# A change to a kernel

A Trainium2 kernel in raw Bass. Each change is traced through the code before it is run; then its result is given, and at the end why.

## The inputs

From the reference program:

~~~python
kernel_name = 'mk_conv_preact_d2_conv_nchw64_r2_cadf5b'
~~~

The reference program's inputs, by name, type and shape:

~~~text
x: float32 [8, 32, 128, 128]
L0_conv_depthwise_weights: float32 [32, 1, 3, 3]
L0_conv_pointwise_weights: float32 [32, 32, 1, 1]
L0_conv_attention_weights: float32 [32, 32]
L0_conv_global_attention_weight: float32 [32, 32]
L1_conv_w_off: float32 [64, 32, 3, 3]
L1_conv_w_conv: float32 [32, 32, 3, 3]
L1_conv_b_conv: float32 [32]
~~~

## The kernel

This version passes the check below. Parts that the changes do not touch are left out, as marked.

~~~python
import concourse.bass as bass
from concourse import mybir
from contextlib import ExitStack
def deformable_preact_kernel(nc, x, dw_w, pw_w, att_w, glob_w, off_w, conv_w, conv_b, out):
    fp32 = mybir.dt.float32
    int32 = mybir.dt.int32
    ALU = mybir.AluOpType
    ACT = mybir.ActivationFunctionType
    AX = mybir.AxisListType.X
    NB, C, H, W = x.shape
    Q = C
    P = 4 * Q
    S = H // 2
    BL = H // 4
    WP = W + 2
    HQ, WQ = H // 2, W // 2
    WQP = WQ + 2
    KR = 8
    NK = HQ // KR
    NG = BL // 4
    CH = KR * WQ
    TAPS = 9
    EPS = 1e-5
# ... lines 24 to 32 stand in the diff
            return ctx.enter_context(nc.sbuf_tensor(name, shape, dt))
        def pb(name, shape):
# ... lines 35 to 42 stand in the diff
        row_wts = [sb(f"row_wts{n}", [P, 2, KR, WQ]) for n in range(2)]
        col_wts = [sb(f"col_wts{n}", [P, KR, 2, WQ]) for n in range(2)]
        dv = [sb(f"dv{n}", [P, KR + 1, WQ]) for n in range(2)]
# ... lines 46 to 49 left out
        side2 = sb("side2", [P, KR, 2, WQ])
        mapped = sb("mapped", [P, 4 * KR, WQ])
        w1_base = sb("w1_base", [P, 3, 2 * C])
        w1 = sb("w1", [P, 3, 2 * C])
        wo_base = sb("wo_base", [P, 3, P])
        wo = [sb(f"wo{n}", [P, 3, P]) for n in range(2)]
        w2_base = sb("w2_base", [P, 3, 2 * C])
        w2 = sb("w2", [P, 3, 2 * C])
        mean_x = sb("mean_x", [P, 1])
# ... lines 59 to 66 stand in the diff
        minus_one = sb("minus_one", [P, 1])
        newton = sb("newton", [Q, 1])
        bias_1 = sb("bias_1", [P, 1])
        bias_o = sb("bias_o", [P, 2])
        bias_2 = sb("bias_2", [P, 1])
        conv_b_col = sb("conv_b_col", [P, 1])
        far = [sb(f"far{n}", [P, NK]) for n in range(2)]
        far_image = sb("far_image", [P, NB])
# ... lines 75 to 101 left out
        mix_t = flat[:, 4030:4062]
        off_ps = [pb(f"off_ps{n}", [P, 2 * CH]) for n in range(2)]
        c1_ps = [pb(f"c1_ps{n}", [P, 4 * W]) for n in range(2)]
# ... lines 105 to 115 stand in the diff
        b1_summed = sem("b1_summed")
        bo_summed = sem("bo_summed")
        b2_summed = sem("b2_summed")
        b1_ready = sem("b1_ready")
        bo_ready = sem("bo_ready")
        b2_ready = sem("b2_ready")
        conv1_done = sem("conv1_done")
        x1_ready = sem("x1_ready")
        off_done = sem("off_done")
        off_used = sem("off_used")
        wts_ready = sem("wts_ready")
        maps_ready = sem("maps_ready")
        centre_ready = sem("centre_ready")
        mapped_ready = sem("mapped_ready")
        side_done = sem("side_done")
        conv2_done = sem("conv2_done")
        out_ready = sem("out_ready")
# ... lines 133 to 151 left out
        def _(sp):
            sp.dma_start(w_off_sb, off_w.rearrange("o c a b -> o (c a b)")).then_inc(s_load, DMA)
            sp.dma_start(w_conv_sb, conv_w.rearrange("o c a b -> o (c a b)")).then_inc(s_load, DMA)
            sp.dma_start(pw_sb, pw_w.rearrange("o c a b -> o (c a b)")).then_inc(s_load, DMA)
            sp.dma_start(soft_in[:, 0, :], att_w).then_inc(s_load, DMA)
            sp.dma_start(soft_in[:, 1, :], glob_w).then_inc(s_load, DMA)
            for j in range(4):
# ... lines 159 to 184 stand in the diff
                        lo = max(lo, 0) if hh == 0 else lo
                        hi = min(hi, HQ - 1) if hh == 1 else hi
                        c0, c1 = (0, WQ + 1) if wh == 0 else (WQ - 1, W)
                        d0 = 1 if wh == 0 else 0
                        q = 2 * wh + hh
                        for odd in range(2):
                            a = lo + (odd - lo) % 2
# ... lines 192 to 198 stand in the diff
                for wh in range(2):
                    for hh in range(2):
                        q = 2 * wh + hh
                        s = (HQ * hh + 2 * KR * dc) // 2
                        for odd in range(2):
                            sp.dma_start(map_pairs[Q + Q * odd:2 * Q + Q * odd, s:s + KR, 1 + WQ * wh:1 + WQ * wh + WQ],
                                         mapped[Q * q:Q * q + Q, base + odd:base + 2 * KR - 1 + odd:2, :])\
                              .then_inc(map_moved[dc], DMA)
                wait_apart(map_moved[dc], MAP_DMAS * DMA * i + 8 * DMA)
                for hh in range(2):
                    s = (HQ * hh + 2 * KR * dc) // 2
                    a = max(s, 1)
                    e = min(s + KR, S - 1)
                    sp.dma_start(map_pairs[3 * Q:P, a - 1:s + KR - 1, 1:W + 1],
# ... lines 213 to 280 stand in the diff
                    for k in range(NK):
                        for band in range(NS):
                            wait_apart(source_used, NK * NS * b + NS * k + band + 1)
                            for q in range(4):
                                for r in range(4):
                                    sp.dma_start(source[Q * q:Q * q + Q, r:BL:4, :],
                                                 x1_rows[0][Q * r:Q * r + Q, 8 * band:8 * band + 8, :])\
                                      .then_inc(source_loaded, DMA)
                        if k % 2 == 1:
# ... lines 290 to 299 stand in the diff
            pe.wait_ge(s_setup["dve"], 2)
            for t in range(TAPS):
# ... lines 302 to 306 left out
            nc.tensor.matmul(c1_ps[0][0:32, 0:32], soft_e[:, 1, :], ident[0:32, 0:32], start=True, stop=True)\
              .then_inc(s_setup["pe"], 1)
            pe.wait_ge(s_setup["dve"], 3)
# ... lines 310 to 322 stand in the diff
                for t in range(2):
                    for kx in range(3):
# ... lines 325 to 331 stand in the diff
                if m == 1:
# ... lines 333 to 339 stand in the diff
                for kx in range(3):
                    last = nc.tensor.matmul(c1_ps[0][:, 0:1], wo[par][:, kx, :], mean_1[par][:, :],
                                            start=(kx == 0), stop=(kx == 2))
                last.then_inc(bo_summed, 1)
            def conv2(i, n):
                if n == 0:
                    pe.wait_ge(b2_ready, i + 1)
                    pe.wait_ge(map_moved[0], MAP_DMAS * DMA * (i + 1))
                if n <= 2:
                    pe.wait_ge(map_moved[n + 1], MAP_DMAS * DMA * (i + 1))
                for m in range(*OUT_STEPS[n]):
                    if m >= 2:
                        pe.wait_ge(out_ready, 8 * i + m - 1)
                    conv_2rows(c2_ps[m % 2], w2, map_pairs, OUT_GROUPS[m]).then_inc(conv2_done, 1)
            def offsets(par, k):
                for n in range(2):
# ... lines 356 to 362 stand in the diff
                    if k == 0:
# ... lines 364 to 391 stand in the diff
                turn(2 * n + 1, 1, True, True)
                turn(2 * n + 2, 0, True, True)
            turn(NB - 1, 1, True, False)
# ... lines 395 to 399 left out
            pe.wait_ge(is_far_ready, 1)
            with pe.If(pe.value_load(is_far[0:1, 0:1], min_val=0, max_val=1) != 0):
# ... lines 402 to 408 stand in the diff
                        pe.wait_ge(halo_x1[half], 4 * DMA * (v + 1))
                    for k in range(NK):
                        pe.wait_ge(off_used, NK * v + k - 1)
                        offsets(0, k)
                    pe.wait_ge(w2_ready, v + 1)
                    pe.wait_ge(out_ready, 8 * v)
                    mean_sum(c2_ps[0], 0, w2, mean_1[0]).then_inc(b2_summed, 1)
# ... lines 416 to 418 left out
        def _(act):
            act.wait_ge(s_setup["dve"], 1)
            for a in range(2):
                nc.scalar.activation(soft_e[:, a, :], soft_in[:, a, :], ACT.Exp, bias=soft_m[:, a:a + 1],
                                     accum_out=soft_s[:, a:a + 1]).then_inc(s_setup["act"], 1)
            def x1_group(i, par, m, prev):
                g = m
                if m == 0:
                    act.wait_ge(b1_summed, i + 1)
# ... lines 428 to 434 stand in the diff
                                     c1_ps[m % 2][:, :].rearrange("p (b w) -> p b w", b=4),
                                     ACT.Identity, bias=bias_1[:, :]).then_inc(x1_ready, 1)
            def offset_biases(i):
                act.wait_ge(bo_summed, i + 1)
                src = c1_ps[0][:, 0:1]
# ... lines 440 to 445 stand in the diff
                    act.wait_ge(side_done, NK * i + k - 1)
                    act.wait_ge(centre_ready, NK * i + k - 1)
                dr = off_ps[k % 2][:, 0:2 * CH:2].rearrange("p (h w) -> p h w", h=KR)
                dc = off_ps[k % 2][:, 1:2 * CH:2].rearrange("p (h w) -> p h w", h=KR)
                n = k % 2
                act.activation(row_wts[n][:, 0, :, :], dr, ACT.Relu, bias=bias_o[:, 0:1])
# ... lines 452 to 457 stand in the diff
                act.activation(off_ps[n][:, :], off_ps[n][:, :], ACT.Relu, bias=minus_one[:, :],
                               accum_out=far[par][:, k:k + 1]).then_inc(off_used, 1)
            def clamp(i, part):
                act.wait_ge(quad_x1[part], 8 * DMA * (i + 1))
                lo, hi = (0, HQ // 2) if part == 0 else (HQ // 2, HQ + 2)
                dst, src = (0, 1) if part == 0 else (HQ + 1, HQ)
                for q in ((0, 2) if part == 0 else (1, 3)):
                    d0 = 1 - q // 2
                    act.activation(x1_quads[Q * q:Q * q + Q, dst, d0:d0 + WQ + 1],
                                   x1_quads[Q * q:Q * q + Q, src, d0:d0 + WQ + 1], ACT.Copy).then_inc(clamped, 1)
                act.wait_ge(clamped, 8 * i + 4 * part + 2)
                act.activation(x1_quads[0:64, lo:hi, 0:1], x1_quads[0:64, lo:hi, 1:2], ACT.Copy).then_inc(clamped, 1)
                act.activation(x1_quads[64:128, lo:hi, WQ + 1:WQ + 2], x1_quads[64:128, lo:hi, WQ:WQ + 1],
                               ACT.Copy).then_inc(clamped, 1)
# ... lines 472 to 487 stand in the diff
                turn(2 * n + 2, 0, True, True)
            turn(NB - 1, 1, True, False)
            act.wait_ge(is_far_ready, 1)
# ... lines 491 to 498 stand in the diff
                    for k in range(NK):
                        act.wait_ge(off_done, NK * v + k + 1)
                        act.wait_ge(mapped_ready, NK * v + k)
                        for a in range(2):
# ... lines 503 to 508 stand in the diff
            pool.memset(centre_tap[:, :], 0.0).then_inc(pool_step, 1)
            pool.memset(minus_one[:, :], -1.0)
            pool.memset(ones[:, :], 1.0)
            pool.wait_ge(pool_step, 2)
            pool.affine_select(out=ident, in_=ident, compare_op=ALU.not_equal, fill=1.0, base=0,
                               pattern=[[-1, 64]], channel_multiplier=1).then_inc(s_setup["pool"], 1)
            pool.affine_select(out=centre_tap[:, :], in_=centre_tap[:, :], compare_op=ALU.not_equal, fill=1.0,
                               base=-Q, pattern=[[-1, 2 * C]], channel_multiplier=1).then_inc(s_setup["pool"], 1)
            pool_base = 2
            def turn(i, prev):
                steps = [0]
                def step(ins):
                    steps[0] += 1
                    ins.then_inc(pool_step, 1)
                def settle(apart=False):
                    pool.wait_ge(pool_step, pool_base + POOL_STEPS * i + steps[0])
                    if apart:
                        pool.sem_inc(pool_step, 1)
                        steps[0] += 1
# ... lines 528 to 572 left out
        def _(dve):
            steps = [0]
            base = [0]
            def step(ins):
                steps[0] += 1
                return ins.then_inc(dve_step, 1)
            def settle(apart=False):
                dve.wait_ge(dve_step, base[0] + steps[0])
                if apart:
                    dve.sem_inc(dve_step, 1)
                    steps[0] += 1
# ... lines 584 to 590 left out
            dve.tensor_scalar(soft_m, soft_r, -1.0, None, ALU.mult).then_inc(s_setup["dve"], 1)
            dve.wait_ge(s_setup["act"], 2)
# ... lines 593 to 597 left out
            for r in range(4):
                step(dve.tensor_copy(att_rep[:, Q * r:Q * r + Q], soft_e[:, 0, :]))
# ... lines 600 to 606 stand in the diff
            dve.tensor_copy(pg, c1_ps[1][0:32, 0:32]).then_inc(s_setup["dve"], 1)
            dve.wait_ge(s_setup["pe"], 3)
            step(dve.tensor_copy(mix_t, c2_ps[0][:, 0:32]))
            settle()
            for rp in range(2):
                for ky in range(3):
# ... lines 613 to 619 left out
                        off_ps[0][p, 192 * ky:192 * ky + 192].rearrange("p (x c o) -> p x o c", x=3, o=2)))
                    step(dve.tensor_copy(w2_base[p, :, C * rp:C * rp + C],
# ... lines 622 to 632 stand in the diff
                    step(dve.tensor_copy(mean[Q * q:Q * q + Q, :], mv[:, 0:1]))
                settle()
                step(dve.tensor_scalar(rs[:, :].bitcast(int32), var_eps[:, :].bitcast(int32), -0.5,
                                       float(0x5f3759df), ALU.mult, ALU.add))
                for _ in range(4):
                    settle()
                    step(dve.tensor_scalar(newton[:, :], rs[:, :], rs[:, :], var_eps[:, :], ALU.mult, ALU.mult))
                    settle()
                    step(dve.tensor_scalar(newton[:, :], newton[:, :], -0.5, 1.5, ALU.mult, ALU.add))
                    settle()
                    step(dve.tensor_tensor(rs[:, :], rs[:, :], newton[:, :], ALU.mult))
                settle()
# ... lines 645 to 680 stand in the diff
            def prepare_conv2(i, par):
                pads(map_pairs, mean_1[par])
# ... lines 683 to 700 stand in the diff
                dve.wait_ge(wts_ready, NK * i + k + 1)
                def both_sides(rows):
                    a = rows
                    return bass.AP(tensor=a.tensor, offset=a.offset,
                                   ap=[list(a.ap[0]), list(a.ap[1]), [1, 2], [1, WQ]])
                def twice(w):
                    return bass.AP(tensor=w.tensor, offset=w.offset,
                                   ap=[list(w.ap[0]), list(w.ap[1]), [0, 2], [1, WQ]])
                step(dve.tensor_tensor(side[:, :, :, :], both_sides(dhv[n][:, 1:KR + 1, 0:WQ]),
# ... lines 710 to 723 stand in the diff
                if k >= 4:
                    dve.wait_ge(map_moved[k // 2 - 2], MAP_DMAS * DMA * (i + 1))
# ... lines 726 to 766 stand in the diff
                steps[0] = 0
                turn(i, par, prev, nxt)
# ... lines 769 to 776 left out
            dve.wait_ge(off_used, NK * NB)
            dve.reduce_max(far_image[:, NB - 1:NB], far[1][:, :], AX).then_inc(far_ready, 1)
# ... lines 779 to 790 left out
            def general_chunk(b, k):
# ... lines 792 to 805 left out
                for band in range(NS):
                    dve.wait_ge(source_loaded, 16 * DMA * (NK * NS * b + NS * k + band + 1))
                    step(dve.memset(dist[:, 0:1, 0:1], 0.0))
                    with dve.Fori(0, 32) as row:
# ... lines 810 to 823 left out
                        dve.tensor_tensor(total, total, term, ALU.add).then_inc(hat_step, 1)
                    dve.wait_ge(hat_step, (((b * NK + k) * NS + band) * 32 + 32) * (4 * W + 6) + 1)
                    dve.sem_inc(source_used, 1)
                dve.sem_inc(mapped_ready, 1)
            dve.wait_ge(is_far_ready, 1)
            with dve.If(dve.value_load(is_far[0:1, 0:1], min_val=0, max_val=1) != 0):
                dve.wait_ge(grid_ready, 9)
                dve.sem_inc(source_used, 1)
                dve.sem_inc(hat_step, 1)
                general_base = start + DVE_STEPS * NB
                with dve.Fori(0, NB) as b:
# ... lines 835 to 849 stand in the diff
_INS = ['x', 'L0_conv_depthwise_weights', 'L0_conv_pointwise_weights', 'L0_conv_attention_weights',
        'L0_conv_global_attention_weight', 'L1_conv_w_off', 'L1_conv_w_conv', 'L1_conv_b_conv']
# ... lines 852 to 869 left out
~~~

## The check

Each version is built for the chip and then run in the instruction-level simulator with its race detector on. The run must end, and the outputs must be finite and agree with the reference within bounds. A version can fail by a data race, a semaphore race, a deadlock, NaN or inf, wrong values, a read of memory that it has not written, or a refusal by the build. The simulator fills memory that was never written with NaN and refuses most reads of bytes that still belong to an earlier tile.

## Change 1, to the kernel above

~~~diff
--- before.py
+++ after.py
@@ -24,9 +24,12 @@
     DMA = 16
     MAP_DMAS = 12
     STORES = 4
-    OUT_GROUPS = [0, 1, 5, 2, 6, 3, 7, 4]
+    X_DMAS = [5, 4]
+    OUT_GROUPS = [0, 1, 5, 2, 3, 4, 6, 7]
     OUT_STEPS = [(0, 1), (1, 3), (3, 5), (5, 8)]
-    STORE_BLOCKS = [(0, 8), (8, 32)]
+    STORE_BLOCKS = [(0, 8), (8, 16), (16, 32)]
+    STORE_AFTER = [2, 5, 8]
+    CONV1_PLAN = [(0, 0), (0, 0), (0, 0), (0, 1), (1, 4), (4, 6), (6, 8), (8, 8)]
     ctx = ExitStack()
     with ctx:
         def sb(name, shape, dt=fp32):
@@ -35,8 +38,7 @@
             return ctx.enter_context(nc.psum_tensor(name, shape, fp32))
         def sem(name):
             return ctx.enter_context(nc.semaphore(name))
-        x_pairs = sb("x_pairs", [P, S + 1, WP])
-        x1_pairs = sb("x1_pairs", [P, S, WP])
+        pairs = [sb(f"pairs{n}", [P, S, WP]) for n in range(2)]
         map_pairs = sb("map_pairs", [P, S, WP])
         x1_rows = [sb(f"x1_rows{n}", [P, BL, W]) for n in range(2)]
         x1_quads = sb("x1_quads", [P, HQ + 2, WQP])
@@ -59,8 +61,9 @@
         mean_1 = [sb(f"mean_1{n}", [P, 1]) for n in range(2)]
         rstd_1 = [sb(f"rstd_1{n}", [P, 1]) for n in range(2)]
         rstd_x = sb("rstd_x", [P, 1])
-        stats = sb("stats", [P, 10, 6])
-        stats_c = side2[0:Q, 0:4, 0, 0:60].rearrange("p q (n s) -> p q n s", s=6)
+        stats_x = sb("stats_x", [P, NG, 6])
+        stats_1 = sb("stats_1", [P, NG, 6])
+        stats_c = side2[0:Q, 0:4, 0, 0:6 * NG].rearrange("p q (n s) -> p q n s", s=6)
         mv = sb("mv", [Q, 2])
         var_eps = sb("var_eps", [Q, 1])
         rs = sb("rs", [Q, 1])
@@ -105,11 +108,11 @@
         c2_ps = [pb(f"c2_ps{n}", [P, 4 * W]) for n in range(2)]
         s_load = sem("weights_loaded")
         s_setup = {e: sem(f"setup_{e}") for e in ("pool", "dve", "act", "pe")}
-        x_loaded = sem("x_loaded")
+        x_loaded = [sem(f"x_loaded{n}") for n in range(2)]
         halo_x1 = [sem(f"x1_pairs_loaded{n}") for n in range(2)]
         quad_x1 = [sem(f"x1_quads_loaded{n}") for n in range(2)]
         map_moved = [sem(f"map_moved{n}") for n in range(4)]
-        stored = [sem(f"stored{n}") for n in range(2)]
+        stored = [sem(f"stored{n}") for n in range(3)]
         w1_ready = sem("w1_ready")
         wo_ready = sem("wo_ready")
         w2_ready = sem("w2_ready")
@@ -159,26 +162,32 @@
                 sp.dma_start(dw_sb[Q * j:Q * j + Q, :], dw_w.rearrange("c o a b -> c (o a b)")).then_inc(s_load, DMA)
                 sp.dma_start(conv_b_col[Q * j:Q * j + Q, :],
                              conv_b.rearrange("(c o) -> c o", o=1)).then_inc(s_load, DMA)
-            def load_x(i):
+            def load_x(i, par, half):
+                base = half * S // 2
                 for j in range(4):
-                    lo, hi = (1 if j == 0 else 0), (S - 1 if j == 3 else S)
+                    lo, hi = base, base + S // 2
+                    if j == 0:
+                        lo = max(lo, 1)
+                    if j == 3:
+                        hi = min(hi, S - 1)
                     first = 2 * lo - 1 + j
                     rows = x[i, :, first:first + 2 * (hi - lo) - 1:2, :]
-                    sp.dma_start(x_pairs[Q * j:Q * j + Q, lo:hi, 1:W + 1], rows).then_inc(x_loaded, DMA)
-                sp.dma_start(x_pairs[0:Q, S:S + 1, 1:W + 1], x[i, :, H - 1:H, :]).then_inc(x_loaded, DMA)
+                    sp.dma_start(pairs[par][Q * j:Q * j + Q, lo:hi, 1:W + 1], rows).then_inc(x_loaded[half], DMA)
+                if half == 0:
+                    sp.dma_start(pairs[par][0:Q, 0:1, 1:W + 1], x[i, :, H - 1:H, :]).then_inc(x_loaded[half], DMA)
             def move_x1_pairs(par, half):
                 lo, hi = half * BL // 2, (half + 1) * BL // 2
                 for odd in range(2):
                     src, dst = (slice(0, 3 * Q), slice(Q, P)) if odd == 0 else (slice(Q, P), slice(0, 3 * Q))
-                    sp.dma_start(x1_pairs[dst, 2 * lo + odd:2 * hi - 1 + odd:2, 1:W + 1],
+                    sp.dma_start(pairs[par][dst, 2 * lo + odd:2 * hi - 1 + odd:2, 1:W + 1],
                                  x1_rows[par][src, lo:hi, :]).then_inc(halo_x1[half], DMA)
                 a = max(lo, 1)
-                sp.dma_start(x1_pairs[0:Q, 2 * a:2 * hi - 1:2, 1:W + 1],
+                sp.dma_start(pairs[par][0:Q, 2 * a:2 * hi - 1:2, 1:W + 1],
                              x1_rows[par][3 * Q:P, a - 1:hi - 1, :]).then_inc(halo_x1[half], DMA)
                 e = min(hi, BL - 1)
-                sp.dma_start(x1_pairs[3 * Q:P, 2 * lo + 1:2 * e:2, 1:W + 1],
+                sp.dma_start(pairs[par][3 * Q:P, 2 * lo + 1:2 * e:2, 1:W + 1],
                              x1_rows[par][0:Q, lo + 1:e + 1, :]).then_inc(halo_x1[half], DMA)
-            def move_x1_quads(half):
+            def move_x1_quads(par, half):
                 for wh in range(2):
                     for hh in range(2):
                         lo, hi = ((-1, HQ // 2 - 2) if half == 0 else (HQ // 2 - 1, HQ))
@@ -192,7 +201,7 @@
                             n = (hi - a) // 2 + 1
                             slot = (HQ * hh + a) // 2
                             sp.dma_start(x1_quads[Q * q:Q * q + Q, a + 1:a + 2 * n:2, d0:d0 + c1 - c0],
-                                         x1_pairs[Q + Q * odd:2 * Q + Q * odd, slot:slot + n, 1 + c0:1 + c1])\
+                                         pairs[par][Q + Q * odd:2 * Q + Q * odd, slot:slot + n, 1 + c0:1 + c1])\
                               .then_inc(quad_x1[half], DMA)
             def move_mapped(i, dc):
                 base = 2 * KR * (dc % 2)
@@ -213,68 +222,76 @@
                                  map_pairs[Q:2 * Q, a:s + KR, 1:W + 1]).then_inc(map_moved[dc], DMA)
                     sp.dma_start(map_pairs[0:Q, s + 1:e + 1, 1:W + 1],
                                  map_pairs[2 * Q:3 * Q, s:e, 1:W + 1]).then_inc(map_moved[dc], DMA)
-            def store(i, par, half):
-                b, e = STORE_BLOCKS[half]
+            def store(i, par, part):
+                b, e = STORE_BLOCKS[part]
                 image = out[i].rearrange("c (b r) w -> c b r w", r=4)
                 for r in range(4):
-                    sp.dma_start(image[:, b:e, r, :], x1_rows[par][Q * r:Q * r + Q, b:e, :]).then_inc(stored[half], DMA)
+                    sp.dma_start(image[:, b:e, r, :], x1_rows[par][Q * r:Q * r + Q, b:e, :]).then_inc(stored[part], DMA)
             def wait_apart(sem_, value):
                 sp.wait_ge(sem_, value)
                 sp.sem_inc(sp_step, 1)
-            def turn(i, par, prev, nxt):
+            def segment(i, par, prev, nxt):
                 if nxt:
-                    wait_apart(conv1_done, 8 * (i + 1))
-                    load_x(i + 1)
-                wait_apart(x1_ready, 8 * (i + 1))
+                    if prev:
+                        wait_apart(off_done, NK * (i - 1) + NK // 2)
+                    load_x(i + 1, 1 - par, 0)
                 if prev:
-                    wait_apart(off_done, NK * (i - 1) + NK // 2)
+                    wait_apart(mapped_ready, NK * (i - 1) + 4)
+                    move_mapped(i - 1, 1)
+                wait_apart(x1_ready, 8 * i + 5)
                 move_x1_pairs(par, 0)
-                if prev:
-                    wait_apart(off_done, NK * i)
+                wait_apart(x1_ready, 8 * i + 8)
                 move_x1_pairs(par, 1)
                 if prev:
                     wait_apart(centre_ready, NK * (i - 1) + NK // 2)
                 for half in range(2):
                     wait_apart(halo_x1[half], 4 * DMA * (i + 1))
-                move_x1_quads(0)
+                move_x1_quads(par, 0)
                 if prev:
-                    wait_apart(centre_ready, NK * i)
-                move_x1_quads(1)
+                    wait_apart(mapped_ready, NK * (i - 1) + 6)
+                    move_mapped(i - 1, 2)
+                if nxt:
+                    if prev:
+                        wait_apart(off_done, NK * i)
+                    load_x(i + 1, 1 - par, 1)
                 if prev:
                     wait_apart(mapped_ready, NK * i)
                     move_mapped(i - 1, 3)
-                    wait_apart(out_ready, 8 * (i - 1) + 2)
-                    store(i - 1, 1 - par, 0)
+                    wait_apart(centre_ready, NK * i)
+                move_x1_quads(par, 1)
+                if prev:
+                    for part in range(3):
+                        wait_apart(out_ready, 8 * (i - 1) + STORE_AFTER[part])
+                        store(i - 1, 1 - par, part)
                     wait_apart(conv2_done, 8 * i)
-                sp.wait_ge(s_setup["dve"], 5)
-                for dc in range(3):
-                    wait_apart(mapped_ready, NK * i + 2 * dc + 2)
-                    move_mapped(i, dc)
-                    if dc == 1 and prev:
-                        wait_apart(out_ready, 8 * i)
-                        store(i - 1, 1 - par, 1)
-            load_x(0)
-            turn(0, 0, False, True)
+                else:
+                    sp.wait_ge(s_setup["dve"], 5)
+                wait_apart(mapped_ready, NK * i + 2)
+                move_mapped(i, 0)
+            for half in range(2):
+                load_x(0, 0, half)
+            segment(0, 0, False, True)
             with sp.Fori(0, (NB - 2) // 2) as n:
-                turn(2 * n + 1, 1, True, True)
-                turn(2 * n + 2, 0, True, True)
-            turn(NB - 1, 1, True, False)
-            sp.wait_ge(mapped_ready, NK * NB)
-            move_mapped(NB - 1, 3)
-            sp.wait_ge(out_ready, 8 * (NB - 1) + 2)
-            store(NB - 1, 1, 0)
-            sp.wait_ge(out_ready, 8 * NB)
-            store(NB - 1, 1, 1)
-            for half in range(2):
-                sp.wait_ge(stored[half], STORES * DMA * NB)
+                segment(2 * n + 1, 1, True, True)
+                segment(2 * n + 2, 0, True, True)
+            segment(NB - 1, 1, True, False)
+            for dc in (1, 2, 3):
+                sp.wait_ge(mapped_ready, NK * (NB - 1) + 2 * dc + 2)
+                move_mapped(NB - 1, dc)
+            for part in range(3):
+                sp.wait_ge(out_ready, 8 * (NB - 1) + STORE_AFTER[part])
+                store(NB - 1, 1, part)
+            for part in range(3):
+                sp.wait_ge(stored[part], STORES * DMA * NB)
             sp.wait_ge(is_far_ready, 1)
             with sp.If(sp.value_load(is_far[0:1, 0:1], min_val=0, max_val=1) != 0):
                 with sp.Fori(0, NB) as b:
                     v = b + NB
                     wait_apart(conv1_done, 8 * v)
-                    load_x(b)
+                    wait_apart(off_done, NK * v)
+                    for half in range(2):
+                        load_x(b, 0, half)
                     wait_apart(x1_ready, 8 * v + 8)
-                    wait_apart(off_done, NK * v)
                     for half in range(2):
                         move_x1_pairs(0, half)
                     wait_apart(conv2_done, 8 * v)
@@ -290,10 +307,10 @@
                             wait_apart(mapped_ready, NK * v + k + 1)
                             move_mapped(v, k // 2)
                     wait_apart(out_ready, 8 * v + 8)
-                    for half in range(2):
-                        store(b, 0, half)
-                    for half in range(2):
-                        wait_apart(stored[half], STORES * DMA * (v + 1))
+                    for part in range(3):
+                        store(b, 0, part)
+                    for part in range(3):
+                        wait_apart(stored[part], STORES * DMA * (v + 1))
         @block.tensor
         def _(pe):
             pe.wait_ge(s_setup["pool"], 2)
@@ -310,13 +327,13 @@
             nc.tensor.matmul(c1_ps[1][0:32, 0:32], pw_sb, glob_t, start=True, stop=True).then_inc(s_setup["pe"], 1)
             pe.wait_ge(s_setup["dve"], 4)
             nc.tensor.matmul(c2_ps[0][:, 0:32], att_rep, pg, start=True, stop=True).then_inc(s_setup["pe"], 1)
-            def conv_2rows(bank, weights, pairs, g):
+            def conv_2rows(bank, weights, rows, g):
                 last = None
                 for kx in range(3):
                     for t in range(2):
                         s = 8 * g + t
                         last = nc.tensor.matmul(bank[64 * t:64 * t + 64, :], weights[:, kx, :],
-                                                pairs[:, s:s + 7:2, kx:kx + W], start=(kx == 0), stop=(kx == 2))
+                                                rows[:, s:s + 7:2, kx:kx + W], start=(kx == 0), stop=(kx == 2))
                 return last
             def mean_sum(bank, col, weights, mean):
                 last = None
@@ -325,7 +342,7 @@
                         last = nc.tensor.matmul(bank[64 * t:64 * t + 64, col:col + 1], weights[:, kx, :], mean[:, :],
                                                 start=(kx == 0), stop=(kx == 2))
                 return last
-            def conv1(i, m):
+            def conv1(i, par, m):
                 if m == 0:
                     pe.wait_ge(w1_ready, i + 1)
                     mean_sum(c1_ps[1], 0, w1, mean_x).then_inc(b1_summed, 1)
@@ -333,7 +350,7 @@
                     pe.wait_ge(b1_ready, i + 1)
                 if m >= 2:
                     pe.wait_ge(x1_ready, 8 * i + m - 1)
-                conv_2rows(c1_ps[m % 2], w1, x_pairs, m).then_inc(conv1_done, 1)
+                conv_2rows(c1_ps[m % 2], w1, pairs[par], m).then_inc(conv1_done, 1)
             def offsets_bias(i, par):
                 pe.wait_ge(wo_ready, i + 1)
                 pe.wait_ge(x1_ready, 8 * i + 8)
@@ -356,7 +373,7 @@
                     for kx in range(3):
                         s = KR * k + 4 * n
                         last = nc.tensor.matmul(off_ps[k % 2][:, CH * n:CH * n + CH], wo[par][:, kx, :],
-                                                x1_pairs[:, s:s + 4, kx:kx + W], start=(kx == 0), stop=(kx == 2))
+                                                pairs[par][:, s:s + 4, kx:kx + W], start=(kx == 0), stop=(kx == 2))
                 last.then_inc(off_done, 1)
             def turn(i, par, prev, nxt):
                 for k in range(NK):
@@ -364,28 +381,23 @@
                         pe.wait_ge(bo_ready, i + 1)
                     if k % 4 == 0:
                         pe.wait_ge(halo_x1[k // 4], 4 * DMA * (i + 1))
-                    if k >= 2:
-                        pe.wait_ge(off_used, NK * i + k - 1)
-                    elif prev:
+                    if prev or k >= 2:
                         pe.wait_ge(off_used, NK * i + k - 1)
                     offsets(par, k)
-                    if k == 0 and prev:
-                        conv2(i - 1, 1)
-                    if k == 2 and prev:
-                        conv2(i - 1, 2)
-                    if k == 3 and prev:
-                        conv2(i - 1, 3)
-                    if k == 6:
+                    if k in (0, 2, 3) and prev:
+                        conv2(i - 1, {0: 1, 2: 2, 3: 3}[k])
+                    if k == 5:
                         pe.wait_ge(w2_ready, i + 1)
                         mean_sum(c2_ps[0], 0, w2, mean_1[par]).then_inc(b2_summed, 1)
+                    if nxt:
+                        for m in range(*CONV1_PLAN[k]):
+                            conv1(i + 1, 1 - par, m)
+                    if k == 6:
                         conv2(i, 0)
-                    if 3 <= k <= 6 and nxt:
-                        conv1(i + 1, 2 * (k - 3))
-                        conv1(i + 1, 2 * (k - 3) + 1)
                 if nxt:
                     offsets_bias(i + 1, 1 - par)
             for m in range(NG):
-                conv1(0, m)
+                conv1(0, 0, m)
             offsets_bias(0, 0)
             turn(0, 0, False, True)
             with pe.Fori(0, (NB - 2) // 2) as n:
@@ -402,7 +414,7 @@
                 with pe.Fori(0, NB) as b:
                     v = b + NB
                     for m in range(NG):
-                        conv1(v, m)
+                        conv1(v, 0, m)
                     offsets_bias(v, 0)
                     pe.wait_ge(bo_ready, v + 1)
                     for half in range(2):
@@ -428,7 +440,7 @@
                     nc.scalar.activation(bias_1[:, :], c1_ps[1][:, 0:1], ACT.Identity, bias=mean_x[:, :],
                                          scale=-1.0).then_inc(b1_ready, 1)
                     act.wait_ge(b1_ready, i + 1)
-                if prev and m in (0, 2):
+                if prev and m in (0, 2, 4):
                     act.wait_ge(stored[m // 2], STORES * DMA * (i - 1))
                 act.wait_ge(conv1_done, 8 * i + m + 1)
                 nc.scalar.activation(x1_rows[par][:, 4 * g:4 * g + 4, :],
@@ -440,6 +452,10 @@
                 act.activation(bias_o[:, 0:1], src, ACT.Copy, scale=-1.0)
                 act.activation(bias_o[:, 1:2], src, ACT.Copy).then_inc(bo_ready, 1)
                 act.wait_ge(bo_ready, i + 1)
+            def conv2_bias(i):
+                act.wait_ge(b2_summed, i + 1)
+                act.activation(bias_2[:, :], c2_ps[0][:, 0:1], ACT.Identity, bias=conv_b_col[:, :],
+                               scale=-1.0).then_inc(b2_ready, 1)
             def weights(i, par, k, prev):
                 act.wait_ge(off_done, NK * i + k + 1)
                 if prev or k >= 2:
@@ -452,6 +468,8 @@
                 act.activation(row_wts[n][:, 1, :, :], dr, ACT.Relu, bias=bias_o[:, 1:2], scale=-1.0)
                 act.activation(col_wts[n][:, :, 0, :], dc, ACT.Relu, bias=bias_o[:, 1:2], scale=-1.0)
                 act.activation(col_wts[n][:, :, 1, :], dc, ACT.Relu, bias=bias_o[:, 0:1]).then_inc(wts_ready, 1)
+            def sum_far(i, par, k):
+                n = k % 2
                 act.wait_ge(wts_ready, NK * i + k + 1)
                 act.activation(off_ps[n][:, :], off_ps[n][:, :], ACT.Abs, bias=bias_o[:, 0:1]).then_inc(abs_ready, 1)
                 act.wait_ge(abs_ready, NK * i + k + 1)
@@ -472,16 +490,23 @@
             def turn(i, par, prev, nxt):
                 for k in range(NK):
                     weights(i, par, k, prev)
-                    if k in (0, 2):
-                        clamp(i, k // 2)
-                    if 3 <= k <= 6 and nxt:
-                        x1_group(i + 1, 1 - par, 2 * (k - 3), prev)
-                        x1_group(i + 1, 1 - par, 2 * (k - 3) + 1, prev)
+                    if k == 5:
+                        conv2_bias(i)
+                    groups = list(range(*CONV1_PLAN[k])) if nxt else []
+                    for m in groups[:1]:
+                        x1_group(i + 1, 1 - par, m, prev)
+                    sum_far(i, par, k)
+                    for m in groups[1:]:
+                        x1_group(i + 1, 1 - par, m, prev)
+                    if k == 2:
+                        clamp(i, 1)
                 if nxt:
                     offset_biases(i + 1)
+                    clamp(i + 1, 0)
             for m in range(NG):
                 x1_group(0, 0, m, False)
             offset_biases(0)
+            clamp(0, 0)
             turn(0, 0, False, True)
             with act.Fori(0, (NB - 2) // 2) as n:
                 turn(2 * n + 1, 1, True, True)
@@ -491,8 +516,8 @@
             with act.If(act.value_load(is_far[0:1, 0:1], min_val=0, max_val=1) != 0):
                 with act.Fori(0, NB) as b:
                     v = b + NB
-                    for half in range(2):
-                        act.wait_ge(stored[half], STORES * DMA * v)
+                    for part in range(3):
+                        act.wait_ge(stored[part], STORES * DMA * v)
                     for m in range(NG):
                         x1_group(v, 0, m, False)
                     offset_biases(v)
@@ -503,6 +528,8 @@
                             d = off_ps[k % 2][:, a:2 * CH:2].rearrange("p (h w) -> p h w", h=KR)
                             last = act.activation(coord[:, a, :, :], d, ACT.Identity, bias=bias_o[:, 0:1])
                         last.then_inc(off_used, 1)
+                        if k == 0:
+                            conv2_bias(v)
         @block.gpsimd
         def _(pool):
             pool.memset(ident, 0.0).then_inc(pool_step, 1)
@@ -600,7 +627,7 @@
             for w in (w1_base, wo_base, w2_base):
                 step(dve.memset(w[:, :, :], 0.0))
             settle()
-            dve.memset(x_pairs[0:Q, 0:1, :], 0.0).then_inc(s_setup["dve"], 1)
+            dve.sem_inc(s_setup["dve"], 1)
             dve.wait_ge(s_setup["pe"], 1)
             dve.tensor_copy(glob_t, c1_ps[0][0:32, 0:32]).then_inc(s_setup["dve"], 1)
             dve.wait_ge(s_setup["pe"], 2)
@@ -622,11 +649,11 @@
                                          off_ps[1][p, 96 * ky:96 * ky + 96].rearrange("p (x c) -> p x c", x=3)))
             settle()
             dve.sem_inc(s_setup["dve"], 1)
-            def norm(n_stats, mean, rstd):
+            def norm(stats, mean, rstd):
                 for q in range(4):
-                    step(dve.tensor_copy(stats_c[:, q, 0:n_stats, :], stats[Q * q:Q * q + Q, 0:n_stats, :]))
+                    step(dve.tensor_copy(stats_c[:, q, :, :], stats[Q * q:Q * q + Q, :, :]))
                 settle(apart=True)
-                step(dve.bn_aggr(mv[:, :], stats_c[:, :, 0:n_stats, :]))
+                step(dve.bn_aggr(mv[:, :], stats_c[:, :, :, :]))
                 settle()
                 step(dve.tensor_scalar(var_eps[:, :], mv[:, 1:2], EPS, None, ALU.add))
                 for q in range(4):
@@ -645,36 +672,29 @@
                 for q in range(4):
                     step(dve.tensor_copy(rstd[Q * q:Q * q + Q, :], rs[:, :]))
                 settle()
-            def pads(pairs, mean):
-                step(dve.tensor_copy(pairs[:, 0:S, 0:WP:WP - 1], mean[:, :].unsqueeze(2).broadcast_to([P, S, 2])))
-                step(dve.tensor_copy(pairs[0:Q, 0, 1:W + 1], mean[0:Q, :].broadcast_to([Q, W])))
-                step(dve.tensor_copy(pairs[3 * Q:P, S - 1, 1:W + 1], mean[3 * Q:P, :].broadcast_to([Q, W])))
-            def x_stats(i):
-                dve.wait_ge(x_loaded, 5 * DMA * (i + 1))
-                step(dve.bn_stats(stats[:, 0, :], x_pairs[:, 0, 1:W + 1]))
-                step(dve.bn_stats(stats[:, 1, :], x_pairs[:, 2:7:2, 1:W + 1]))
-                for g in range(1, NG):
-                    step(dve.bn_stats(stats[:, g + 1, :], x_pairs[:, 8 * g:8 * g + 7:2, 1:W + 1]))
-                settle()
-                step(dve.bn_stats(stats[0:Q, 0, :], x_pairs[0:Q, S, 1:W + 1]))
-                settle()
-                norm(NG + 1, mean_x, rstd_x)
-                pads(x_pairs, mean_x)
+            def pads(rows, mean):
+                step(dve.tensor_copy(rows[:, :, 0:WP:WP - 1], mean[:, :].unsqueeze(2).broadcast_to([P, S, 2])))
+                step(dve.tensor_copy(rows[0:Q, 0, 1:W + 1], mean[0:Q, :].broadcast_to([Q, W])))
+                step(dve.tensor_copy(rows[3 * Q:P, S - 1, 1:W + 1], mean[3 * Q:P, :].broadcast_to([Q, W])))
+            def x_stats(i, par, half):
+                dve.wait_ge(x_loaded[half], X_DMAS[half] * DMA * (i + 1))
+                for g in range(NG // 2 * half, NG // 2 * (half + 1)):
+                    step(dve.bn_stats(stats_x[:, g, :], pairs[par][:, 8 * g:8 * g + 7:2, 1:W + 1]))
+            def x_norm(par):
+                settle()
+                norm(stats_x, mean_x, rstd_x)
+                pads(pairs[par], mean_x)
                 step(dve.tensor_scalar(w1[:, :, :], w1_base[:, :, :], rstd_x[:, :], None, ALU.mult))
                 settle()
                 dve.tensor_tensor(w1[:, 1, :], w1[:, 1, :], centre_tap[:, :], ALU.add).then_inc(w1_ready, 1)
             def x1_stats(i, par, m):
                 g = m
                 dve.wait_ge(x1_ready, 8 * i + m + 1)
-                step(dve.bn_stats(stats[:, m, :], x1_rows[par][:, 4 * g:4 * g + 4, :]))
-            def x1_norm(i, par):
-                settle()
-                norm(NG, mean_1[par], rstd_1[par])
-                if isinstance(i, int) and i == 0:
-                    pass
-                else:
-                    dve.wait_ge(off_done, NK * i)
-                pads(x1_pairs, mean_1[par])
+                step(dve.bn_stats(stats_1[:, m, :], x1_rows[par][:, 4 * g:4 * g + 4, :]))
+            def x1_norm(par):
+                settle()
+                norm(stats_1, mean_1[par], rstd_1[par])
+                pads(pairs[par], mean_1[par])
                 settle()
                 dve.tensor_scalar(wo[par][:, :, :], wo_base[:, :, :], rstd_1[par][:, :], None, ALU.mult)\
                    .then_inc(wo_ready, 1)
@@ -683,18 +703,19 @@
                 settle()
                 dve.tensor_scalar(w2[:, :, :], w2_base[:, :, :], rstd_1[par][:, :], None, ALU.mult)\
                    .then_inc(w2_ready, 1)
-            def conv2_bias(i):
-                dve.wait_ge(b2_summed, i + 1)
-                dve.tensor_tensor(bias_2[:, :], conv_b_col[:, :], c2_ps[0][:, 0:1], ALU.subtract).then_inc(b2_ready, 1)
-                dve.wait_ge(b2_ready, i + 1)
+            def add_group(i, par, m):
+                g = OUT_GROUPS[m]
+                rows = x1_rows[par][:, 4 * g:4 * g + 4, :]
+                dve.wait_ge(conv2_done, 8 * i + m + 1)
+                dve.scalar_tensor_tensor(rows, c2_ps[m % 2][:, :].rearrange("p (b w) -> p b w", b=4), bias_2[:, :],
+                                         rows, ALU.add, ALU.add).then_inc(out_ready, 1)
             def add_conv2(i, par, n):
                 for m in range(*OUT_STEPS[n]):
-                    g = OUT_GROUPS[m]
-                    rows = x1_rows[par][:, 4 * g:4 * g + 4, :]
-                    dve.wait_ge(conv2_done, 8 * i + m + 1)
-                    dve.scalar_tensor_tensor(rows, c2_ps[m % 2][:, :].rearrange("p (b w) -> p b w", b=4), bias_2[:, :],
-                                             rows, ALU.add, ALU.add).then_inc(out_ready, 1)
-            def deform(i, k):
+                    add_group(i, par, m)
+            def deform(i, k, between):
+                def other():
+                    if between:
+                        between.pop(0)()
                 n = k % 2
                 dve.wait_ge(mapped_ready, NK * i + k)
                 dve.wait_ge(maps_ready, NK * i + k + 1)
@@ -710,14 +731,18 @@
                                        twice(row_wts[n][:, 0, :, :]), ALU.mult))
                 step(dve.tensor_tensor(side2[:, :, :, :], both_sides(dhv[n][:, 0:KR, 0:WQ]),
                                        twice(row_wts[n][:, 1, :, :]), ALU.mult))
+                other()
                 settle()
                 step(dve.tensor_tensor(side[:, :, :, :], side[:, :, :, :], side2[:, :, :, :], ALU.subtract))
+                other()
                 settle()
                 step(dve.tensor_tensor(side[:, :, :, :], side[:, :, :, :], both_sides(dh[n][:, 1:KR + 1, 0:WQ]),
                                        ALU.add))
+                other()
                 settle()
                 dve.tensor_tensor(side[:, :, :, :], side[:, :, :, :], col_wts[n][:, :, :, :], ALU.mult)\
                    .then_inc(side_done, 1)
+                other()
                 dve.wait_ge(side_done, NK * i + k + 1)
                 dve.wait_ge(centre_ready, NK * i + k + 1)
                 ring = mapped[:, KR * (k % 4):KR * (k % 4) + KR, :]
@@ -726,41 +751,47 @@
                 elif not (isinstance(i, int) and i == 0):
                     dve.wait_ge(map_moved[k // 2 + 2], MAP_DMAS * DMA * i)
                 step(dve.tensor_tensor(ring, centre[n][:, :, :], side[:, :, 0, :], ALU.subtract))
+                other()
                 settle()
                 dve.tensor_tensor(ring, ring, side[:, :, 1, :], ALU.add).then_inc(mapped_ready, 1)
+                while between:
+                    other()
             def turn(i, par, prev, nxt):
-                for k in range(NK):
-                    if k == 0 and nxt:
-                        x_stats(i + 1)
-                    if k == 1 and prev:
-                        add_conv2(i - 1, 1 - par, 1)
-                    if k == 2 and prev:
-                        dve.wait_ge(off_used, NK * i)
-                        step(dve.reduce_max(far_image[:, bass.ds(i - 1, 1)], far[1 - par][:, :], AX))
-                    if k == 3 and prev:
-                        add_conv2(i - 1, 1 - par, 2)
-                    if k == 4:
-                        if prev:
-                            add_conv2(i - 1, 1 - par, 3)
-                        prepare_conv2(i, par)
-                    if k >= 4 and nxt:
-                        x1_stats(i + 1, 1 - par, 2 * (k - 4))
-                        x1_stats(i + 1, 1 - par, 2 * (k - 4) + 1)
-                    if k == 6:
-                        conv2_bias(i)
-                    if k == 7:
-                        add_conv2(i, par, 0)
-                        if nxt:
-                            x1_norm(i + 1, 1 - par)
-                    deform(i, k)
+                def adds(n):
+                    return [lambda m=m: add_group(i - 1, 1 - par, m) for m in range(*OUT_STEPS[n])] if prev else []
+                def stats(m):
+                    return [lambda m=m: x1_stats(i + 1, 1 - par, m)] if nxt else []
+                if nxt:
+                    x_stats(i + 1, 1 - par, 0)
+                deform(i, 0, adds(1))
+                if nxt:
+                    x_stats(i + 1, 1 - par, 1)
+                    x_norm(1 - par)
+                deform(i, 1, [])
+                if prev:
+                    dve.wait_ge(off_used, NK * i)
+                    step(dve.reduce_max(far_image[:, bass.ds(i - 1, 1)], far[1 - par][:, :], AX))
+                deform(i, 2, adds(2))
+                deform(i, 3, adds(3))
+                prepare_conv2(i, par)
+                deform(i, 4, stats(0) + stats(1) + stats(2))
+                deform(i, 5, stats(3) + stats(4) + stats(5))
+                if nxt:
+                    x1_stats(i + 1, 1 - par, 6)
+                    x1_stats(i + 1, 1 - par, 7)
+                    x1_norm(1 - par)
+                deform(i, 6, [])
+                deform(i, 7, [lambda: add_group(i, par, 0)])
             def fill(upto):
                 assert steps[0] <= upto, (steps[0], upto)
                 if steps[0] < upto:
                     dve.sem_inc(dve_step, upto - steps[0])
-            x_stats(0)
+            for half in range(2):
+                x_stats(0, 0, half)
+            x_norm(0)
             for m in range(NG):
                 x1_stats(0, 0, m)
-            x1_norm(0, 0)
+            x1_norm(0)
             start = steps[0]
             def counted_turn(i, par, prev, nxt):
                 base[0] = start + DVE_STEPS * i
@@ -835,15 +866,16 @@
                     v = b + NB
                     base[0] = general_base + GENERAL_STEPS * b
                     steps[0] = 0
-                    x_stats(v)
+                    for half in range(2):
+                        x_stats(v, 0, half)
+                    x_norm(0)
                     for m in range(NG):
                         x1_stats(v, 0, m)
-                    x1_norm(v, 0)
+                    x1_norm(0)
                     dve.wait_ge(out_ready, 8 * v)
                     prepare_conv2(v, 0)
                     for k in range(NK):
                         general_chunk(b, k)
-                    conv2_bias(v)
                     for n in range(4):
                         add_conv2(v, 0, n)
                     fill(GENERAL_STEPS)
~~~

### Trace

1. The diff, hunk by hunk.
 - Constants: `X_DMAS`, a new `OUT_GROUPS`, three `STORE_BLOCKS`, `STORE_AFTER`, `CONV1_PLAN`.
 - Buffers: `x_pairs` and `x1_pairs` become `pairs[0..1]`; `stats` becomes `stats_x` and `stats_1`.
 - Semaphores: `x_loaded` becomes two, one per half; `stored` becomes three.
 - SP: `load_x(i, par, half)`; `turn` becomes `segment` with reordered waits; the tail and the general branch are changed.
 - PE: conv1 reads `pairs[par]`; the order inside `turn` changes; the mean sum moves to k=5.
 - ACT: takes over `conv2_bias`; `sum_far` is split from `weights`; `clamp(i+1, 0)` moves to the end of a turn; the general branch gains `conv2_bias(v)`.
 - DVE: the x statistics are split in halves; adds and statistics are fed between the steps of `deform`.

2. Shapes. `STORE_BLOCKS` ends at 32, so BL=32, H=128, S=64, HQ=64, NK=8 and NG=8. `stats_c` takes 6·8=48 of 64 columns. Space falls slightly: 129 slots of pairs become 128, and the statistics grow from 60 to 96 floats. Nothing there.

3. Statistics coverage. Even slots with j=0..3 hold rows -1..126; the fifth DMA puts row H-1 into `pairs[par][0:Q, 0:1]`, where row -1 would be. All 128 rows are counted with equal weights. `pads` overwrites that slot after `x_norm`'s settles. The values are sound.

4. Does `move_x1_pairs(par, 0)` overwrite x that conv1 still needs? It writes slots 0..31, which belong to conv1 groups 0..3. It waits `wait_apart(x1_ready, 8 * i + 5)`; ACT's fifth group itself waited on `conv1_done` 8i+5. Its source rows reach 16, which is in group 4. The wait covers both.

5. Output order. `OUT_GROUPS` 0 | 1,5 | 2,3 | 4,6,7 against `map_moved`: group 5 needs moves 0, 1 and 2, and step 1 waits for move 2; groups 2 and 3 wait for move 3. Stores after 2, 5 and 8 adds cover groups 0-1, 2-3 and 4-7. ACT waits on `stored[m // 2]` at m=0, 2, 4, which are rows 0, 8 and 16. These match.

6. Could the middle turn deadlock? At k=3 PE does offsets 3, conv2 m=5..7, then conv1 0. m=7 needs the add of m=5, inside `deform(i, 3)`, which needs only weights(3). At k=5 ACT's `conv2_bias` needs PE's mean sum, which needs `w2_ready`; that is set after `deform(i, 3)`. conv2(i, 0) at k=6 needs `map_moved[1]`, issued by the next segment after `mapped_ready` 8i+4. Each wait points backwards.

7. `bias_2` is now written by ACT. The adds of the previous image read it; ACT's write follows `b2_summed`, PE's `w2_ready` wait, and DVE's `prepare_conv2` placed after those adds. DVE's next read follows `conv2_done`, which follows PE's `b2_ready` wait. Closed.

8. `x_loaded` in the loop. Image i+2's half 0 is loaded in segment i+1. SP has by then waited `mapped_ready` 8i+2, and DVE did `x_stats(i + 1, 1 - par, 0)` before `deform(i, 0)`. So the earlier wait is over before new increments start. The steady state is ordered.

9. First trip. The prologue is `for half in range(2): load_x(0, 0, half)`, then `segment(0, 0, False, True)`. Its first lines are `if nxt:`, `if prev: wait_apart(...)` and `load_x(i + 1, 1 - par, 0)`. With prev False the wait is not emitted, so SP issues `load_x(1, 1, 0)` straight after `load_x(0, 0, 1)`. Its first wait is the later `x1_ready` 5.
 Increments then outstanding on `x_loaded[0]`: 5·16=80 from image 0 and 80 from image 1, ten DMAs with no wait between them. DVE's first x wait is `dve.wait_ge(x_loaded[half], X_DMAS[half] * DMA * (i + 1))`, which is 80.

10. Does anything keep image 1's increments behind that wait? The old `turn` had `wait_apart(conv1_done, 8 * (i + 1))` before `load_x(i + 1)`; for i=0 that followed DVE's wait through `w1_ready`. That line is removed, and nothing replaces it when prev is False. Queue order does not help: the Trainium skill's DMA page says that two DMAs in flight on one semaphore can fill each other's count, because engines finish independently and completion is not FIFO per issuing engine. So 80 can be met by a mix, and DVE may read `pairs[0]` before image 0 has landed. Half 1 escapes: `load_x(1, 1, 1)` comes after SP's `x1_ready` waits, which follow DVE's half-1 wait.

11. Another place: segment 1 loads image 2 into `pairs[0]` slots 0..31 after `off_done` 4. `move_x1_quads(0, 1)` read slots 15..32 there. For i≥1, `conv2_done` leads back through ACT's `clamp(i, 1)`. For i=0 the printed waits (`mapped_ready` 2, `off_done` 4) do not reach that clamp; Pool's waits are left out. A possible data race, much later in the run.

12. The general branch. ACT calls `conv2_bias(v)` at k=0 and waits for `b2_summed`, but PE sums only after all eight offsets, and its offsets(0, 3) waits `off_used` 8v+2 while ACT has given only 8v+1. That hangs if `is_far` is nonzero. The branch depends on the data and comes after the main run.

13. Ranking. The shared `x_loaded[0]` is met first, at DVE's first x wait, independent of data: the wait for 80 can be satisfied by image 1's increments. The unordered read of `pairs[0]` is its consequence. The forecast is a semaphore race; the later quads read and the hang in the general branch come behind it.

Verdict before the run: it fails with a semaphore race (chance of passing: 5 in 100).

### Result

The version failed with a semaphore race.

~~~text
SemaphoreRace: DVE (I-4222) waits for semaphore $105 x_loaded0 >= 80, which can be met by SP (I-65) (incremented it to 16), SP (I-66) (incremented it to 32), SP (I-67) (incremented it to 48), SP (I-68) (incremented it to 64), SP (I-69) (incremented it to 80) and also by SP (I-74) (incremented it to 96), SP (I-75) (incremented it to 112), SP (I-76) (incremented it to 128), SP (I-77) (incremented it to 144), SP (I-78) (incremented it to 160): on hardware the wait may pass after either.
~~~

## Trying a fix

Steps 9 and 10 found it: DVE's `x_loaded0 >= 80` counts SP I-65 to I-69, image 0, yet I-74 to I-78, image 1, can fill it. The first trip's load must follow that wait; `w1_ready` proves it. The same segment entry also needs step 11's quads guard, and step 12's `conv2_bias(v)` must move.

~~~diff
--- before.py
+++ after.py
@@ -235,4 +235,7 @@
                     if prev:
                         wait_apart(off_done, NK * (i - 1) + NK // 2)
+                        wait_apart(quad_x1[1], 8 * DMA * i)
+                    else:
+                        wait_apart(w1_ready, i + 1)
                     load_x(i + 1, 1 - par, 0)
                 if prev:
@@ -529,5 +532,5 @@
                             last = act.activation(coord[:, a, :, :], d, ACT.Identity, bias=bias_o[:, 0:1])
                         last.then_inc(off_used, 1)
-                        if k == 0:
+                        if k == NK - 1:
                             conv2_bias(v)
         @block.gpsimd
~~~

DVE raises `w1_ready` after both x waits of image 0, so image 1's increments come after them. `quad_x1[1] >= 128 * i` counts DMAs that SP issued one segment earlier, so it cannot block on later work, and no later increment can fill it. In the general branch ACT now gives every `off_used` before it waits for `b2_summed`. The risk is a further ordering that this early stop hid, perhaps in Pool's left-out waits; a pass is likely. Chance of passing: 77 in 100.

The patched version passed the check.

The run confirms that the first trip no longer races; it was not run on a chip. The `w1_ready` wait cures the fault with more order than needed: image 1's first load loses its overlap with image 0's half 1 statistics and norm. "The first trip's load must follow that wait" is too strict: it would also be enough for SP to wait for `x_loaded[0] >= 80` before `load_x(1, 1, 0)`, since image 1's increments would then come after all those that DVE's wait counts.

"also needs step 11's quads guard" says too much: step 11 found only a possible data race.

## Why change 1 failed

The rule is in the message and in the Trainium skill's DMA page: two DMAs in flight on one semaphore can fill each other's count. A chip could therefore read `pairs[0]` before image 0 has landed; not run.

Before the change, `wait_apart(conv1_done, 8 * (i + 1))` kept the next load behind DVE's x wait, because conv1 follows `w1_ready`.

The trace in hindsight. One word in step 6 is too strong: `deform(i, 3)` does not need "only" weights(3), since it also waits for `maps_ready`, which no printed line increments. The passing run bears out that the main run does not deadlock. Steps 9 and 10 decided the case, and they hold.

Step 11 rested partly on Pool lines that are left out. The patched version adds a wait on the quads there, so its run does not tell whether the left-out waits already gave that order.

Step 12's hang recounts from the printed lines. The patched version moves ACT's `conv2_bias(v)` to the last k, after every `off_used` of the image, which removes that circular wait. No result shows whether the branch was taken, so neither the hang nor its repair is proven by a run.

To carry over. When a load is hoisted to prefetch the next image, run the first trip with every `if prev:` wait left out, and check that the next image's increments can begin only after the consumer's wait on the shared DMA semaphore is over, or after all the increments that this wait counts have arrived.
